# Reordering of the setup phase on the tensor and vector engines: clock warm-up, correction and base matmuls, output bias assembly

A Trainium2 kernel in raw Bass, reviewed for correctness before it was run.

## The reference

~~~python
import numpy as np
import jax
import jax.numpy as jnp
def _softmax(x, axis=-1):
    return jax.nn.softmax(x, axis=axis)
def _gelu(x):
    return jax.nn.gelu(x, approximate=True)
def _silu(x):
    return jax.nn.silu(x)
def _sigmoid(x):
    return jax.nn.sigmoid(x)
def _layernorm(x, axis=-1, eps=1e-05):
    m = jnp.mean(x, axis=axis, keepdims=True)
    v = jnp.var(x, axis=axis, keepdims=True)
    return (x - m) / jnp.sqrt(v + eps)
def _scatter_add(tgt, idx, src, axis=0):
    return tgt.at[idx].add(src)
def _segment_sum(src, seg, n):
    return jax.ops.segment_sum(src, seg, n)
kernel_name = 'mk_seq_postln_d1_jaxref_r8_70a1f8'
def setup_inputs(seed: int=0):
    np.random.seed(seed)
    _w = jnp.asarray
    def _L0_attn_setup():
        import jax, jax.numpy as jnp
        import numpy as np
        LN_EPS = 1e-05
        key = jax.random.key(seed)
        ks = jax.random.split(key, 5)
        B, S, E, H = (4, 128, 128, 16)
        sd = E ** (-0.5)
        return {'x': jax.random.normal(ks[0], (B, S, E), jnp.float32), 'Wq': jax.random.normal(ks[1], (E, E), jnp.float32) * sd, 'Wk': jax.random.normal(ks[2], (E, E), jnp.float32) * sd, 'Wv': jax.random.normal(ks[3], (E, E), jnp.float32) * sd, 'bias_table': jax.random.normal(ks[4], (2 * S - 1, H), jnp.float32) * 0.02, 'ln_gamma': jnp.ones((E,), jnp.float32), 'ln_beta': jnp.zeros((E,), jnp.float32)}
    _L0_attn_in = _L0_attn_setup()
    def _L0_ffn_setup():
        import jax, jax.numpy as jnp
        import numpy as np
        B, T, D, FF, E, TOP_K = (8, 256, 128, 512, 8, 2)
        key = jax.random.key(seed)
        kx, kr, k1, k2 = jax.random.split(key, 4)
        x = jax.random.normal(kx, (B, T, D), dtype=jnp.float32)
        Wr = jax.random.normal(kr, (E, D), dtype=jnp.float32) * 0.02
        W1 = jax.random.normal(k1, (E, D, FF), dtype=jnp.float32) * 0.02
        W2 = jax.random.normal(k2, (E, FF, D), dtype=jnp.float32) * 0.02
        return {'x': x, 'Wr': Wr, 'W1': W1, 'W2': W2}
    _L0_ffn_in = _L0_ffn_setup()
    _d = {'L0_attn_x': _L0_attn_in['x'], 'L0_attn_Wq': _L0_attn_in['Wq'], 'L0_attn_Wk': _L0_attn_in['Wk'], 'L0_attn_Wv': _L0_attn_in['Wv'], 'L0_attn_bias_table': _L0_attn_in['bias_table'], 'L0_attn_ln_gamma': _L0_attn_in['ln_gamma'], 'L0_attn_ln_beta': _L0_attn_in['ln_beta'], 'L0_ffn_Wr': _L0_ffn_in['Wr'], 'L0_ffn_W1': _L0_ffn_in['W1'], 'L0_ffn_W2': _L0_ffn_in['W2']}
    _x0 = _d['L0_attn_x']
    _d['L0_attn_x'] = jax.random.normal(jax.random.fold_in(jax.random.key(seed), 1), (2, 1024, 128), dtype=_x0.dtype)
    del _x0
    return _d
def reference(L0_attn_x, L0_attn_Wq, L0_attn_Wk, L0_attn_Wv, L0_attn_bias_table, L0_attn_ln_gamma, L0_attn_ln_beta, L0_ffn_Wr, L0_ffn_W1, L0_ffn_W2):
    def _L0_attn_ref(x, Wq, Wk, Wv, bias_table, ln_gamma, ln_beta):
        import jax, jax.numpy as jnp
        import numpy as np
        LN_EPS = 1e-05
        B, S, E = x.shape
        H = bias_table.shape[1]
        d = E // H
        scale = E ** (-0.5)
        q = (x @ Wq.T).reshape(B, S, H, d).transpose(0, 2, 1, 3)
        k = (x @ Wk.T).reshape(B, S, H, d).transpose(0, 2, 1, 3)
        v = (x @ Wv.T).reshape(B, S, H, d).transpose(0, 2, 1, 3)
        attn = jax.nn.softmax(jnp.einsum('bhsd,bhtd->bhst', q, k) * scale, axis=-1)
        rel_idx = jnp.arange(S)[:, None] - jnp.arange(S)[None, :] + (S - 1)
        rel_bias = bias_table[rel_idx].transpose(2, 0, 1)
        attn = attn + rel_bias[None]
        out = jnp.einsum('bhst,bhtd->bhsd', attn, v)
        out = out.transpose(0, 2, 1, 3).reshape(B, S, E)
        mu = out.mean(-1, keepdims=True)
        var = out.var(-1, keepdims=True)
        out = (out - mu) * jax.lax.rsqrt(var + LN_EPS) * ln_gamma + ln_beta
        return out
    def _L0_ffn_ref(x, Wr, W1, W2):
        import jax, jax.numpy as jnp
        import numpy as np
        B, T, D, FF, E, TOP_K = (8, 256, 128, 512, 8, 2)
        Bs, Ts, Ds = x.shape
        Ne = Wr.shape[0]
        xf = x.reshape(-1, Ds)
        N = xf.shape[0]
        logits = xf @ Wr.T
        topk_vals, topk_idx = jax.lax.top_k(logits, TOP_K)
        w = jax.nn.softmax(topk_vals.astype(jnp.float32), axis=-1).astype(x.dtype)
        idx_flat = topk_idx.reshape(-1)
        w_flat = w.reshape(-1)
        sort_idx = jnp.argsort(idx_flat)
        rev = sort_idx // TOP_K
        sw = w_flat[sort_idx]
        perm = xf[rev]
        S = perm.shape[0]
        chunks = perm.reshape(Ne, S // Ne, Ds)
        h = jax.nn.gelu(jnp.einsum('ecd,edf->ecf', chunks, W1), approximate=False)
        eo = jnp.einsum('ecf,efd->ecd', h, W2).reshape(S, Ds)
        out = jnp.zeros((N, Ds), dtype=x.dtype).at[rev].add(eo * sw[:, None])
        return out.reshape(Bs, Ts, Ds)
    x = L0_attn_x
    x = _layernorm(x + _L0_attn_ref(x, L0_attn_Wq, L0_attn_Wk, L0_attn_Wv, L0_attn_bias_table, L0_attn_ln_gamma, L0_attn_ln_beta), axis=-1)
    x = _layernorm(x + _L0_ffn_ref(x, L0_ffn_Wr, L0_ffn_W1, L0_ffn_W2), axis=-1)
    return x
_drawn_inputs = setup_inputs
def setup_inputs(seed=0):
    import zlib
    import numpy as np
    out = dict(_drawn_inputs(seed))
    spreads = {'L0_attn_ln_gamma': (1.0, 0.2), 'L0_attn_ln_beta': (0.0, 0.1)}
    factors = {}
    for name, (base, spread) in spreads.items():
        noise = np.random.default_rng([zlib.crc32(name.encode()), seed]).standard_normal(out[name].shape)
        drawn = base * np.exp(spread * noise) if base else spread * noise
        out[name] = jnp.asarray(drawn.astype(out[name].dtype))
    for name, factor in factors.items():
        out[name] = (out[name] * factor).astype(out[name].dtype)
    return out
~~~

## The kernel before

This version passed the check below.

Parts that the change does not touch are left out, as marked.

~~~python
from contextlib import ExitStack
import numpy as np
import concourse.bass as bass
from concourse import mybir
F32 = mybir.dt.float32
BF16 = mybir.dt.bfloat16
I32 = mybir.dt.int32
U32 = mybir.dt.uint32
ALU = mybir.AluOpType
ACT = mybir.ActivationFunctionType
AX_X = mybir.AxisListType.X
P = 128
B, S, E = 2, 1024, 128
H = 16
D = E // H
N = B * S
NT = N // P
TABLE = 255
SCALE = float(E) ** -0.5
LN_EPS = 1e-5
NE, FF = 8, 512
CHUNK = 2 * N // NE
FC = FF // P
Q_PARTS = [0, 0, 0, 1, 1, 2]
K_PARTS = [0, 1, 2, 0, 1, 0]
ROWS = D * len(Q_PARTS)
MROWS = 3
HROWS = 64
KROWS = ROWS + MROWS
PAIRS = H // 2
HALF = 512
GH = 4
NG = H // GH
KC = S // P
UNITS = B * (S // HALF) * NG
GROUP = 3
TILES = [(c, hh) for c in range(KC) for hh in range(GH)]
GROUPS = [TILES[i:i + GROUP] for i in range(0, len(TILES), GROUP)]
GPU = len(GROUPS)
RING = 4
ITER_UNITS = NG
ITERS = UNITS // ITER_UNITS
GPI = GPU * ITER_UNITS
ST = HALF // P
VW = 32
ROWF = E + 1
UNIT_DMAS = 5
ROUTE_UNIT = 1
ZROWS = 4
V_ITER = 15
CONST_STEPS = 22
SAFE = 36.0
def build(nc, x_rows, x_t, w_qkv_t, bias_toeplitz, bias_last, gamma, beta, wr_t, w1, w2, out):
    ctx = ExitStack()
    with ctx:
        def sb(name, shape, dt=F32):
            return ctx.enter_context(nc.sbuf_tensor(name, shape, dt))
        def psum(name, shape, dt=F32):
            return ctx.enter_context(nc.psum_tensor(name, shape, dt))
        def sem(name):
            return ctx.enter_context(nc.semaphore(name))
        q_op = nc.dram_tensor("q_op", (B, PAIRS, 2, KROWS, S), BF16, kind="Internal").ap()
        k_op = nc.dram_tensor("k_op", (B, PAIRS, 2, KROWS, S), BF16, kind="Internal").ap()
        by_rank = nc.dram_tensor("by_rank", (NE * N, ROWF), F32, kind="Internal").ap()
        by_slot = nc.dram_tensor("by_slot", (2 * N, E), F32, kind="Internal").ap()
# ... lines 66 to 69 left out
        is_safe = sb("is_safe", [1, 1], I32)
        row_max = sb("row_max", [P, GH * KC])
        neg_max = sb("neg_max", [GH * KC, 2, P])
        max_part = sb("max_part", [GH * KC, MROWS, P], BF16)
        xt_sb = sb("xt_sb", [P, N])
        wqkv_sb = sb("wqkv_sb", [P, 3 * E])
        part = [sb(f"part{j}", [P, 2, N], BF16) for j in range(3)]
        resid = sb("resid", [P, 2, HALF])
        v_aug = sb("v_aug", [P, B * KC, H * VW])
        toep = sb("toep", [P, H, 2 * P])
        last_bc = sb("last_bc", [P, E])
        gamma_bc = sb("gamma_bc", [P, E])
        beta_bc = sb("beta_bc", [P, E])
        xb = sb("xb", [P, NT, E])
        wr_sb = sb("wr_sb", [P, NE])
        wr_c = sb("wr_c", [P, NE])
        ident = sb("ident", [P, P])
        ones = sb("ones", [P, P])
        tri = sb("tri", [P, P], BF16)
        ones_bf = sb("ones_bf", [P, P], BF16)
        pad_rows = sb("pad_rows", [B * PAIRS * 2, 2, HALF], BF16)
        zero_fill = sb("zero_fill", [P, ZROWS * ROWF])
        vsum = sb("vsum", [P, B, 3, E])
        ubase = sb("ubase", [P, B, 3, E])
        corr_t = sb("corr_t", [P, B * NG, 2 * P])
        bias_out = sb("bias_out", [P, NT, E])
        q_g = [sb(f"q_g{i}", [P, 2, HALF], BF16) for i in range(2)]
        k_g = [sb(f"k_g{i}", [P, 2, S], BF16) for i in range(2)]
        v_g = [sb(f"v_g{i}", [P, KC, GH * VW]) for i in range(2)]
        probs = sb("probs", [P, RING, GROUP, HALF])
        out_t = [sb(f"out_t{i}", [P, HALF]) for i in range(2)]
# ... lines 101 to 159 left out
        part1_ready = sem("part1_ready")
        resid_ready = sem("resid_ready")
        part2_ready = sem("part2_ready")
        part3_ready = sem("part3_ready")
# ... lines 164 to 177 left out
        v_copied = sem("v_copied")
        vsum_ready = sem("vsum_ready")
        base_ready = sem("base_ready")
        corr_ready = sem("corr_ready")
        corr_copied = sem("corr_copied")
# ... lines 183 to 232 left out
        SETUP_SLOTS = [scores[i // 3][:, i % 3, :] for i in range(6)] + [bank[0][:], bank[1][:]]
# ... lines 234 to 246 left out
        def _(sp):
# ... lines 248 to 251 left out
            sp.dma_start(toep[:], bias_toeplitz).then_inc(aux_loaded[0], 16)
            sp.dma_start(last_bc[:], bias_last.broadcast_to([P, E])).then_inc(aux_loaded[4], 16)
            for j, ready in enumerate((part1_ready, part2_ready, part3_ready)):
                sp.wait_ge(ready, 4)
# ... lines 256 to 261 left out
            with sp.Fori(0, B) as b:
                sp.wait_ge(batch_stored, b + 1)
                settle(sp)
                with sp.Fori(0, S // HALF) as half:
                    for g in range(NG):
                        i = g % 2
                        sp.wait_ge(unit_done, sp.snap(b * (NG * S // HALF) + half * NG + g + 1))
                        qs = bass.ds(half * HALF, HALF)
                        for a in range(2):
# ... lines 271 to 273 left out
                            sp.dma_start(q_g[i][rows, :, :], q_op[bass.ds(b, 1), 2 * g:2 * g + 2, a, :, qs]
                                         .rearrange("o p r s -> r (o p) s")).then_inc(operands_loaded[i], 16)
                        sp.dma_start(v_g[i][:], v_aug[:, bass.ds(b * KC, KC), g * GH * VW:(g + 1) * GH * VW]
                                     ).then_inc(operands_loaded[i], 16)
            with sp.Fori(0, NE // 2) as c2:
# ... lines 279 to 299 left out
        def _(pool):
# ... lines 301 to 307 left out
            for i, op in enumerate((q_op, k_op)):
                pool.dma_start(op.rearrange("b p a r s -> (b p a) r s")[:, ROWS:KROWS, :]
                               .rearrange("x r (h s) -> x (r h) s", s=HALF),
                               pad_rows[:, i:i + 1, :].broadcast_to([B * PAIRS * 2, MROWS * S // HALF, HALF])
                               ).then_inc(pads_stored, 16)
            step(nc.gpsimd.memset(ones[:], 1.0))
            step(nc.gpsimd.memset(ident[:], 0.0))
            step(nc.gpsimd.memset(ones_bf[:], 1.0))
# ... lines 316 to 324 left out
            va = v_aug[:].rearrange("p c (h w) -> p c h w", w=VW)
            step(nc.gpsimd.memset(va[:, 0:KC, :, D:VW], 0.0))
            step(nc.gpsimd.memset(va[:, KC:, :, D:VW], 0.0))
            pool.wait_ge(const_step, 14)
            step(nc.gpsimd.memset(va[:, :, :, D:D + 1], 1.0))
            step(nc.gpsimd.memset(expo[:], -0.5))
            step(nc.gpsimd.iota(iota8[:], pattern=[[0, ST], [1, NE]], base=0, channel_multiplier=0,
                                allow_small_or_imprecise_dtypes=True))
            step(nc.gpsimd.iota(ids[:], pattern=[[1, 2], [2 * P, NT]], base=0, channel_multiplier=2))
            step(nc.gpsimd.iota(slot_j[:], pattern=[[P, 4 * NE]], base=0, channel_multiplier=1,
                                allow_small_or_imprecise_dtypes=True))
            step(nc.gpsimd.memset(carry[:], 0.0))
            step(nc.gpsimd.memset(carry_bf[:], 0.0))
# ... lines 338 to 346 left out
            pool.dma_start(xb[:], x_rows.rearrange("(t p) d -> p t d", p=P)).then_inc(aux_loaded[1], 16)
            pool.dma_start(gamma_bc[:], gamma.broadcast_to([P, E])).then_inc(aux_loaded[2], 16)
            pool.dma_start(beta_bc[:], beta.broadcast_to([P, E])).then_inc(aux_loaded[3], 16)
            pool.wait_ge(aux_loaded[1], 16)
            pool.wait_ge(aux_loaded[3], 16)
            nc.gpsimd.tensor_tensor(xb[:], xb[:], beta_bc[:].unsqueeze(1).broadcast_to([P, NT, E]), ALU.add
                                    ).then_inc(xb_ready, 1)
            fill = by_rank.rearrange("(p f r) d -> p f (r d)", p=P, r=ZROWS)
            n_fill = fill.shape[1]
            for i in range(2):
                pool.wait_ge(operands_loaded[i], 2 * UNIT_DMAS * 16)
                pool.dma_start(fill[:, i * n_fill // 2:(i + 1) * n_fill // 2, :],
                               zero_fill[:].unsqueeze(1).broadcast_to([P, n_fill // 2, ZROWS * ROWF])
                               ).then_inc(rank_zeroed, 16)
            pool.sem_inc(pay_free, 1)
# ... lines 362 to 370 left out
            G_ITER = 5
# ... lines 372 to 403 left out
            def scatter(i, c):
                for t in range(4):
                    pool.indirect_dma_start(out=by_slot, in_=y_g[i][:, t, :], in_offset=None,
                                            out_offset=bass.IndirectOffsetOnAxis(ap=sidx[i][:, t:t + 1], axis=0)
                                            ).then_inc(slots_sent[i], 16)
            def work_off(i, c, base, turned=True, ahead=True):
                if turned:
                    pool.wait_ge(xg_turned, c + 2)
# ... lines 412 to 451 left out
        def _(act):
            act.dma_start(wr_sb[:], wr_t).then_inc(aux_loaded[5], 16)
            for i in range(9):
                if i < 8:
                    act.wait_ge(proj_ready, i + 1)
                    nc.scalar.copy(piece(0, i), SETUP_SLOTS[i]).then_inc(part1_ready, 1)
                if i > 0:
                    act.wait_ge(resid_ready, i)
                    nc.scalar.copy(piece(1, i - 1), resid[:, (i - 1) % 2, :]).then_inc(part2_ready, 1)
            for i in range(4):
                act.wait_ge(v_ready, i + 1)
                nc.scalar.copy(v_aug[:, 4 * i:4 * i + 4, :].rearrange("p c (h w) -> p c h w", w=VW)[:, :, :, 0:D],
                               SETUP_SLOTS[i].rearrange("p (c h d) -> p c h d", c=4, d=D)).then_inc(v_copied, 1)
            for n in range(B * NG):
                act.wait_ge(corr_ready, n + 1)
                nc.scalar.copy(corr_t[:, n, :], bank[n % 2][:, 0:2 * P]).then_inc(corr_copied, 1)
            act.wait_ge(safe_known, 1)
            with act.If(act.value_load(is_safe[:]) == 0):
# ... lines 470 to 472 left out
                with act.Fori(0, B) as b:
                    for g in range(NG):
                        for a in range(2):
                            rows = slice(a * HROWS, a * HROWS + KROWS)
                            for op, to in ((k_op, max_k), (q_op, max_q)):
                                act.dma_start(to[rows, :, :],
                                              op[bass.ds(b, 1), 2 * g:2 * g + 2, a].rearrange("o p r s -> r (o p) s")
                                              ).then_inc(max_loaded, 16)
                        act.wait_ge(max_split, act.snap(b * NG + g + 1))
                        for j in range(MROWS):
                            act.dma_start(q_op[bass.ds(b, 1), 2 * g:2 * g + 2, :, ROWS + j, :]
                                          .rearrange("o p a (t s) -> (o p a) t s", s=P),
                                          max_part[:, j, :]).then_inc(max_stored, 16)
                        act.wait_ge(max_stored, act.snap(b * (NG * MROWS * 16) + (g + 1) * MROWS * 16))
                    settle(act)
                for i in range(2):
                    for a in range(2):
                        act.dma_start(q_g[i][a * HROWS:a * HROWS + KROWS, :, :],
                                      q_op[0, 2 * i:2 * i + 2, a, :, 0:HALF].rearrange("p r s -> r p s")
                                      ).then_inc(max_loaded, 16)
                act.wait_ge(max_loaded, B * NG * 64 + 64)
            act.sem_inc(maxima_known, 1)
            with act.Fori(0, ITERS) as it:
                for n in range(GPI):
                    size = len(GROUPS[n % GPU])
                    act.wait_ge(scores_ready, act.snap(it * GPI + n + 1))
                    nc.scalar.activation(probs[:, n % RING, 0:size, :], scores[n % 2][:, 0:size, :], ACT.Exp,
                                         scale=SCALE).then_inc(probs_ready, 1)
            act.wait_ge(gap_ready, 1)
            nc.scalar.activation(e_gap[:], gap[:], ACT.Exp).then_inc(e_ready, 1)
            act.wait_ge(const_step, CONST_STEPS)
            nc.scalar.activation(act_spare[:], ones[:, 0:1], ACT.Gelu)
            with act.Fori(0, NE // 2) as c2:
                for i in range(2):
                    for f in range(FC):
                        act.wait_ge(hidden_ready, act.snap(c2 * (2 * FC) + i * FC + f + 1))
                        nc.scalar.activation(h_t[i][:, f, :], SETUP_SLOTS[f], ACT.Gelu).then_inc(gelu_done, 1)
            act.wait_ge(weights_ready, 1)
            for q in range(4):
                act.wait_ge(slots_loaded[q], 16)
                for t in range(ST * q, ST * (q + 1)):
                    ins = nc.scalar.activation(slots[:, t, 0:E], slots[:, t, 0:E], ACT.Identity,
                                               scale=w_pair[:, 0, t:t + 1])
                ins.then_inc(slot0_weighted, 1)
            for q in range(4):
                act.wait_ge(shift_ready, q + 1)
                for t in range(ST * q, ST * (q + 1) if q < 3 else NT - ST // 2):
                    ins = nc.scalar.activation(x1_all[:, t, :], x1_all[:, t, :], ACT.Identity,
                                               bias=shift[:, t:t + 1], scale=rstd[:, t:t + 1])
                ins.then_inc(out_ready, 1)
        @block.tensor
        def _(pe):
            pe.sem_inc(unit_done, 2)
            pe.sem_inc(chunk_done, 2)
            pe.wait_ge(wx_loaded[4], 16)
            def keep_clock_up(n):
                for _ in range(n):
                    nc.tensor.matmul(bank[1][:], ones_bf[:], part[0][:, 0, 0:HALF], start=True, stop=True)
            for i in range(8):
                b, t, th = i // 4, i % 2, i // 2 % 2
                if t == 0:
                    pe.wait_ge(wx_loaded[2 * b + th], 16)
                tok = b * S + th * HALF
                nc.tensor.matmul(SETUP_SLOTS[i], wqkv_sb[:, t * E:(t + 1) * E], xt_sb[:, tok:tok + HALF],
                                 start=True, stop=True).then_inc(proj_ready, 1)
            for i in range(4):
                pe.wait_ge(resid_ready, i + 1)
                for c in range(4):
                    tok = (4 * i + c) * P
                    last = nc.tensor.matmul(SETUP_SLOTS[i][:, c * E:(c + 1) * E], xt_sb[:, tok:tok + P],
                                            wqkv_sb[:, 2 * E:3 * E], start=True, stop=True)
                last.then_inc(v_ready, 1)
            pe.wait_ge(const_step, CONST_STEPS)
            pe.wait_ge(aux_loaded[0], 16)
            pe.wait_ge(aux_loaded[5], 16)
            for b in range(B):
                for g in range(NG):
                    n = b * NG + g
                    if n == 0:
                        pe.wait_ge(resid_ready, 8)
                    if g == 0:
                        pe.wait_ge(v_copied, 2 * (b + 1))
                    if n == NG:
                        pe.wait_ge(bound_ready, 1)
                        nc.tensor.matmul(SETUP_SLOTS[4][0:1, 0:P], bound[:], ident[:], start=True, stop=True
                                         ).then_inc(bound_turned, 1)
                    if n >= 2:
                        pe.wait_ge(corr_copied, n - 1)
                    if n == NG + 2:
                        for bb in range(B):
                            pe.wait_ge(vsum_ready, bb + 1)
                            last = nc.tensor.matmul(SETUP_SLOTS[2 + 3 * bb][:, 0:3 * E], ones[:],
                                                    vsum[:, bb].rearrange("p k e -> p (k e)"), start=True, stop=True)
                        last = nc.tensor.matmul(SETUP_SLOTS[5][:, 3 * E:3 * E + NE], ones[:], wr_sb[:],
                                                start=True, stop=True)
                        last.then_inc(base_ready, 1)
                    for kc, cols in ((KC - 1, slice(0, 2 * P)), (KC - 2, slice(P, 2 * P))):
                        for hh in range(GH):
                            h = GH * g + hh
                            last = nc.tensor.matmul(bank[n % 2][32 * hh:32 * hh + VW, 0:cols.stop - cols.start],
                                                    v_aug[:, b * KC + kc, h * VW:(h + 1) * VW], toep[:, h, cols],
                                                    start=(kc == KC - 1), stop=(kc == KC - 2))
                    last.then_inc(corr_ready, 1)
            for b in range(B):
                pe.wait_ge(corr_copied, NG * (b + 1))
                if b == 1:
                    pe.wait_ge(safe_known, 1)
                for g in range(NG):
                    for st in range(2):
                        last = nc.tensor.transpose(scores[b][:, st, g * P:(g + 1) * P],
                                                   corr_t[:, b * NG + g, st * P:(st + 1) * P], ident[:])
                last.then_inc(corr_turned, 1)
            keep_clock_up(14)
            pe.wait_ge(bias_ready, 2)
            pe.wait_ge(wr_centred, 1)
            def score_group(n, i, k, u):
                if k == 0:
                    pe.wait_ge(operands_loaded[i], u)
                for j, (c, hh) in enumerate(GROUPS[k]):
                    pair, a = hh // 2, hh % 2
                    rows = slice(a * HROWS, (a + 1) * HROWS)
                    last = nc.tensor.matmul(scores[n % 2][:, j, :], k_g[i][rows, pair, c * P:(c + 1) * P],
                                            q_g[i][rows, pair, :], start=True, stop=True)
                last.then_inc(scores_ready, 1)
            def value_group(n, i, k):
                for j, (c, hh) in enumerate(GROUPS[k]):
                    last = nc.tensor.matmul(bank[i][32 * hh:32 * hh + VW, :], v_g[i][:, c, hh * VW:(hh + 1) * VW],
                                            probs[:, n % RING, j, :], start=(c == 0), stop=(c == KC - 1))
                if k == GPU - 1:
                    last.then_inc(unit_done, 1)
            def turn_outputs(u, it, wait):
                i = u % 2
                pe.wait_ge(out_copied, wait)
                for st in range(ST):
                    last = nc.tensor.transpose(bank[i][:, st * P:(st + 1) * P], out_t[i][:, st * P:(st + 1) * P],
                                               ident[:])
                last.then_inc(out_turned, 1)
            def turn_y(it, units_read):
                pe.wait_ge(y_ln_ready, it + 1)
                pe.wait_ge(out_read, units_read + 1)
                for t in range(ST):
                    last = nc.tensor.transpose(bank[0][:, t * P:(t + 1) * P], y_ln[:, t, :], ident[:])
                last.then_inc(y_ln_turned, 1)
            def route_logits(it):
                pe.wait_ge(y_ln_t_copied, it + 1)
                for t in range(ST):
                    last = nc.tensor.matmul(bank[0][:, t * NE:(t + 1) * NE], y_ln_t[:, t * P:(t + 1) * P], wr_c[:],
                                            start=True, stop=True)
                last.then_inc(logits_ready, 1)
            def route_ranks(it):
                pe.wait_ge(mask_ready, it + 1)
                for t in range(ST):
                    o = bank[0][:, t * NE:(t + 1) * NE]
                    nc.tensor.matmul(o, ones_bf[:], carry_bf[:], start=True, stop=False)
                    for s in range(t):
                        nc.tensor.matmul(o, ones_bf[:], mask[:, s, :], start=False, stop=False)
                    last = nc.tensor.matmul(o, tri[:], mask[:, t, :], start=False, stop=True)
                last.then_inc(ranks_ready, 1)
            def unit(u, it, hooks=(), ahead=True):
                i = u % 2
                hooks = dict(hooks)
                for k in range(GPU):
                    n = u * GPU + k
# ... lines 636 to 651 left out
            with pe.If(pe.value_load(is_safe[:]) == 0):
                with pe.Fori(0, B * NG) as n:
                    pe.wait_ge(max_loaded, pe.snap(n * 64 + 64))
                    for j in range(GH * KC):
                        pair, a, st = j // KC // 2, j // KC % 2, j % KC
                        rows = slice(a * HROWS, a * HROWS + ROWS)
                        pe.wait_ge(max_taken, pe.snap(n * (GH * KC) + j + 1))
                        for c in range(2):
                            last = nc.tensor.matmul(scores[j % 2][:, c, :], max_q[rows, pair, st * P:(st + 1) * P],
                                                    max_k[rows, pair, c * HALF:(c + 1) * HALF], start=True, stop=True)
                        last.then_inc(max_scores, 1)
                    pe.wait_ge(max_taken, pe.snap(n * (GH * KC) + GH * KC + 2))
                    nc.tensor.transpose(bank[0][0:GH * KC, 0:P], row_max[:], ident[:]).then_inc(max_turned, 1)
            pe.wait_ge(operands_loaded[0], UNIT_DMAS * 16)
            pe.wait_ge(maxima_known, 1)
            for k in range(2):
                for_k = GROUPS[k]
                for j, (c, hh) in enumerate(for_k):
                    pair, a = hh // 2, hh % 2
                    rows = slice(a * HROWS, (a + 1) * HROWS)
                    last = nc.tensor.matmul(scores[k][:, j, :], k_g[0][rows, pair, c * P:(c + 1) * P],
                                            q_g[0][rows, pair, :], start=True, stop=True)
                last.then_inc(scores_ready, 1)
            unit(0, 0)
# ... lines 676 to 690 left out
            pe.wait_ge(rows_ready, ITERS)
            nc.tensor.matmul(bank[0][:, 0:NE], ones_bf[:], carry_bf[:], start=True, stop=True).then_inc(counts_ready, 1)
            def turn_rows(i, c, n):
                pe.wait_ge(gathered[i], n)
                for t in range(4):
                    last = nc.tensor.transpose(bank[i][:, t * P:(t + 1) * P], xg[i][:, t, 0:E], ident[:])
                last.then_inc(xg_turned, 1)
            def first_product(i, c, n):
                pe.wait_ge(w_loaded[i], n)
                pe.wait_ge(xg_copied, c + 1)
                for f in range(FC):
                    nc.tensor.matmul(SETUP_SLOTS[f], w1_g[i][:, f * P:(f + 1) * P], xg_t[i], start=True, stop=True
                                     ).then_inc(hidden_ready, 1)
            def second_product(i, c, n):
                pe.wait_ge(gelu_done, n)
                for f in range(FC):
                    last = nc.tensor.matmul(SETUP_SLOTS[4], w2_g[i][:, f, :], h_t[i][:, f, :],
                                            start=(f == 0), stop=(f == FC - 1))
                last.then_inc(chunk_done, 1)
            def turn_out(c):
                pe.wait_ge(y_copied, c + 1)
                for t in range(4):
                    last = nc.tensor.transpose(SETUP_SLOTS[5][:, t * P:(t + 1) * P], y_t[:, t * P:(t + 1) * P], ident[:])
                last.then_inc(y_turned, 1)
            def chunk(i, c, last=False):
# ... lines 716 to 723 left out
            pe.wait_ge(slots_known, 1)
            pe.wait_ge(rows_sent, UNITS // NG * 2 * ST * 16)
            keep_clock_up(16)
            turn_rows(0, 0, 64)
            first_product(0, 0, 32)
            with pe.Fori(0, NE // 2 - 1) as c2:
                for i in range(2):
                    chunk(i, pe.snap(c2 * 2 + i))
            chunk(0, NE - 2)
            chunk(1, NE - 1, last=True)
        @block.vector
        def _(dve):
            dve.sem_inc(out_read, 1)
            dve.sem_inc(ranks_read, 1)
            steps = [0]
            def own(ins, base=0):
                steps[0] += 1
                ins.then_inc(v_step, 1)
                dve.wait_ge(v_step, base + steps[0])
            for i in range(9):
                if i < 8:
                    dve.wait_ge(part1_ready, i + 1)
                    if i >= 2:
                        dve.wait_ge(part3_ready, i - 1)
                    nc.vector.tensor_tensor(resid[:, i % 2, :], SETUP_SLOTS[i], piece(0, i), ALU.subtract
                                            ).then_inc(resid_ready, 1)
                if i > 0:
                    dve.wait_ge(part2_ready, i)
                    nc.vector.tensor_tensor(piece(2, i - 1), resid[:, (i - 1) % 2, :], piece(1, i - 1), ALU.subtract
                                            ).then_inc(part3_ready, 1)
            for t in range(2):
                ins = nc.vector.tensor_reduce(qk_max[:, t:t + 1], part[0][:, t, :], AX_X, ALU.max,
                                              apply_absolute_value=True)
            own(ins)
            nc.vector.tensor_tensor(bound[:], qk_max[:, 0:1], qk_max[:, 1:2], ALU.mult).then_inc(bound_ready, 1)
            dve.wait_ge(const_step, CONST_STEPS)
            for b in range(B):
                dve.wait_ge(v_copied, 2 * (b + 1))
                va = v_aug[:, b * KC:(b + 1) * KC, :].rearrange("p c (h w) -> p h w c", w=VW)
                vs = [vsum[:, b, k].rearrange("p (h d) -> p h d", d=D) for k in range(3)]
                own(nc.vector.tensor_reduce(vs[0], va[:, :, 0:D, 0:KC - 2], AX_X, ALU.add))
                own(nc.vector.tensor_tensor(vs[1], vs[0], va[:, :, 0:D, KC - 2], ALU.add))
                nc.vector.tensor_tensor(vs[2], vs[1], va[:, :, 0:D, KC - 1], ALU.add).then_inc(vsum_ready, 1)
            dve.wait_ge(bound_turned, 1)
            own(nc.vector.tensor_reduce(head_bound[:], SETUP_SLOTS[4][0:1, 0:P].rearrange("p (h d) -> p h d", d=D),
                                        AX_X, ALU.add))
            own(nc.vector.tensor_reduce(bound_max[:], head_bound[:], AX_X, ALU.max))
            nc.vector.tensor_scalar(is_safe[:], bound_max[:], SAFE / (SCALE * 1.01), None, ALU.is_le
                                    ).then_inc(safe_known, 1)
            dve.wait_ge(base_ready, 1)
            dve.wait_ge(aux_loaded[4], 16)
            nc.vector.scalar_tensor_tensor(out=wr_c[:], in0=SETUP_SLOTS[5][:, 3 * E:3 * E + NE], scalar=-1.0 / E,
                                           in1=wr_sb[:], op0=ALU.mult, op1=ALU.add).then_inc(wr_centred, 1)
            for b in range(B):
                own(nc.vector.tensor_tensor(ubase[:, b], SETUP_SLOTS[2 + 3 * b][:, 0:3 * E].rearrange("p (k e) -> p k e", k=3),
                                            last_bc[:].unsqueeze(1).broadcast_to([P, 3, E]), ALU.mult))
            for b in range(B):
                ins = nc.vector.tensor_copy(bias_out[:, b * KC + 2:(b + 1) * KC, :],
                                            ubase[:, b, 2:3, :].broadcast_to([P, KC - 2, E]))
            own(ins)
            for b in range(B):
                dve.wait_ge(corr_turned, b + 1)
                nc.vector.tensor_tensor(
                    bias_out[:, b * KC:b * KC + 2, :].rearrange("p t (h d) -> p t h d", d=D),
                    scores[b][:, 0:2, :].rearrange("p t (h w) -> p t h w", w=VW)[:, :, :, 0:D],
                    ubase[:, b, 0:2, :].rearrange("p t (h d) -> p t h d", d=D), ALU.add).then_inc(bias_ready, 1)
            dve.sem_inc(max_taken, 2)
            dve.wait_ge(safe_known, 1)
            with dve.If(dve.value_load(is_safe[:]) == 0):
                with dve.Fori(0, B * NG) as n:
                    for j in range(GH * KC):
                        dve.wait_ge(max_scores, dve.snap(n * (GH * KC) + j + 1))
                        nc.vector.tensor_reduce(row_max[:, j:j + 1], scores[j % 2][:, 0:2, :].rearrange("p c s -> p (c s)"),
                                                AX_X, ALU.max).then_inc(max_taken, 1)
                    dve.wait_ge(max_turned, dve.snap(n + 1))
                    nc.vector.tensor_scalar(neg_max[:, 0, :], bank[0][0:GH * KC, 0:P], -1.0, None, ALU.mult
                                            ).then_inc(max_step, 1)
                    dve.wait_ge(max_step, dve.snap(n * 4 + 1))
                    nc.vector.tensor_copy(max_part[:, 0, :], neg_max[:, 0, :]).then_inc(max_step, 1)
                    dve.wait_ge(max_step, dve.snap(n * 4 + 2))
                    nc.vector.tensor_tensor(neg_max[:, 1, :], neg_max[:, 0, :], max_part[:, 0, :], ALU.subtract
                                            ).then_inc(max_step, 1)
                    dve.wait_ge(max_step, dve.snap(n * 4 + 3))
                    nc.vector.tensor_copy(max_part[:, 1, :], neg_max[:, 1, :]).then_inc(max_step, 1)
                    dve.wait_ge(max_step, dve.snap(n * 4 + 4))
                    nc.vector.tensor_tensor(max_part[:, 2, :], neg_max[:, 1, :], max_part[:, 1, :], ALU.subtract
                                            ).then_inc(max_split, 1)
            def read_unit(u, it):
                i = u % 2
                dve.wait_ge(unit_done, it * ITER_UNITS + u + 3)
                nc.vector.tensor_copy(out_t[i][:], bank[i][:]).then_inc(out_copied, 1)
                dve.wait_ge(out_turned, it * ITER_UNITS + u + 1)
                turned = bank[i][:].rearrange("p (t h w) -> p t h w", t=ST, w=VW)
                own(nc.vector.reciprocal(rden[:], turned[:, :, :, D]), base[0])
                nc.vector.tensor_tensor(
                    attn[:, :, u * GH * D:(u + 1) * GH * D].rearrange("p t (h d) -> p t h d", d=D),
                    turned[:, :, :, 0:D], rden[:].unsqueeze(3).broadcast_to([P, ST, GH, D]), ALU.mult
                ).then_inc(out_read, 1)
            base = [0]
            def statistics(src, n, at=0):
                for t in range(n):
                    ins = nc.vector.bn_stats(stats[:, at + t, :], src(t))
                own(ins, base[0])
                settle(dve)
                for t in range(n):
                    ins = nc.vector.bn_aggr(mv[:, at + t, :], stats[:, at + t, :])
                ins.then_inc(var_ready, 1)
            def normalise(out_ap, src, n, at=0):
                for t in range(n):
                    ins = nc.vector.tensor_scalar(out_ap(t), src(t), mv[:, at + t, 0:1], rstd[:, at + t:at + t + 1],
                                                  ALU.subtract, ALU.mult)
                return ins
            def first_norm(it):
                dve.wait_ge(out_read, it * ITER_UNITS + ITER_UNITS + 1)
                own(nc.vector.tensor_tensor(attn[:], attn[:], bias_out[:, bass.ds(it * ST, ST), :], ALU.add), base[0])
                statistics(lambda t: attn[:, t, :], ST)
                dve.wait_ge(var_ready, it * 2 + 1)
# ... lines 841 to 859 left out
            def route(it):
# ... lines 861 to 870 left out
                nc.vector.tensor_tensor(vals[:, :, bass.ds(it * ST, ST)], top8[:, :, 0:2].rearrange("p t k -> p k t"),
                                        rstd[:, 0:ST].unsqueeze(1).broadcast_to([P, 2, ST]), ALU.mult)
                own(nc.vector.tensor_copy(idx_f[:], idx8[:, :, 0:2].rearrange("p t k -> p k t")), base[0])
                for k in range(2):
                    ins = nc.vector.tensor_tensor(onehot[:, k], iota8[:],
                                                  idx_f[:, k].unsqueeze(2).broadcast_to([P, ST, NE]), ALU.is_equal)
                own(ins, base[0])
                nc.vector.tensor_tensor(mask[:], onehot[:, 0], onehot[:, 1], ALU.add).then_inc(mask_ready, 1)
# ... lines 879 to 932 left out
            def copy_y(i, c, first=False):
                dve.wait_ge(chunk_done, c + 3)
                nc.vector.tensor_copy(y_t, SETUP_SLOTS[4]).then_inc(y_copied, 1)
                dve.wait_ge(y_turned, c + 1)
                if not first:
                    dve.wait_ge(slots_sent[i], c * 32 - 32 * i)
                nc.vector.tensor_copy(y_g[i], SETUP_SLOTS[5].rearrange("p (t d) -> p t d", d=E)).then_inc(y_ready, 1)
            copy_rows(0, 0)
            for c in range(2):
                copy_rows(1 - c, c + 1)
                copy_y(c, c, first=True)
            with dve.Fori(1, NE // 2 - 1) as c2:
                for i in range(2):
# ... lines 946 to 968 left out
_SHAPES = [("out_0_dram", (N, E))]
def kernel(**inputs):
# ... lines 971 to 989 left out
    args = [nc.dram_tensor(n, a.shape, mybir.dt.from_np(a.dtype), kind="ExternalInput").ap() for n, a in arrays.items()]
    out = nc.dram_tensor("out_y", (N, E), F32, kind="ExternalOutput").ap()
# ... lines 992 to 995 left out
~~~

## The change

The change shortens the path from the projections to the first score matmuls. The array is warmed by four dummy matmuls before the correction products, replacing fourteen after the transposes. The base sums over `vsum` and `wr_sb` are taken out of the middle of the correction loop and issued behind its products. On the vector engine the two bias tiles that gate `bias_ready` are computed first, and the plain broadcast into the rest of `bias_out` follows.

~~~diff
--- before.py
+++ after.py
@@ -542,8 +542,10 @@
                     last = nc.tensor.matmul(SETUP_SLOTS[i][:, c * E:(c + 1) * E], xt_sb[:, tok:tok + P],
                                             wqkv_sb[:, 2 * E:3 * E], start=True, stop=True)
                 last.then_inc(v_ready, 1)
             pe.wait_ge(const_step, CONST_STEPS)
+            pe.wait_ge(resid_ready, 8)
+            keep_clock_up(4)
             pe.wait_ge(aux_loaded[0], 16)
             pe.wait_ge(aux_loaded[5], 16)
             for b in range(B):
                 for g in range(NG):
@@ -557,23 +559,22 @@
                         nc.tensor.matmul(SETUP_SLOTS[4][0:1, 0:P], bound[:], ident[:], start=True, stop=True
                                          ).then_inc(bound_turned, 1)
                     if n >= 2:
                         pe.wait_ge(corr_copied, n - 1)
-                    if n == NG + 2:
-                        for bb in range(B):
-                            pe.wait_ge(vsum_ready, bb + 1)
-                            last = nc.tensor.matmul(SETUP_SLOTS[2 + 3 * bb][:, 0:3 * E], ones[:],
-                                                    vsum[:, bb].rearrange("p k e -> p (k e)"), start=True, stop=True)
-                        last = nc.tensor.matmul(SETUP_SLOTS[5][:, 3 * E:3 * E + NE], ones[:], wr_sb[:],
-                                                start=True, stop=True)
-                        last.then_inc(base_ready, 1)
                     for kc, cols in ((KC - 1, slice(0, 2 * P)), (KC - 2, slice(P, 2 * P))):
                         for hh in range(GH):
                             h = GH * g + hh
                             last = nc.tensor.matmul(bank[n % 2][32 * hh:32 * hh + VW, 0:cols.stop - cols.start],
                                                     v_aug[:, b * KC + kc, h * VW:(h + 1) * VW], toep[:, h, cols],
                                                     start=(kc == KC - 1), stop=(kc == KC - 2))
                     last.then_inc(corr_ready, 1)
+                for bb in range(B):
+                    pe.wait_ge(vsum_ready, bb + 1)
+                    last = nc.tensor.matmul(SETUP_SLOTS[2 + 3 * bb][:, 0:3 * E], ones[:],
+                                            vsum[:, bb].rearrange("p k e -> p (k e)"), start=True, stop=True)
+                last = nc.tensor.matmul(SETUP_SLOTS[5][:, 3 * E:3 * E + NE], ones[:], wr_sb[:],
+                                        start=True, stop=True)
+                last.then_inc(base_ready, 1)
             for b in range(B):
                 pe.wait_ge(corr_copied, NG * (b + 1))
                 if b == 1:
                     pe.wait_ge(safe_known, 1)
@@ -581,9 +582,8 @@
                     for st in range(2):
                         last = nc.tensor.transpose(scores[b][:, st, g * P:(g + 1) * P],
                                                    corr_t[:, b * NG + g, st * P:(st + 1) * P], ident[:])
                 last.then_inc(corr_turned, 1)
-            keep_clock_up(14)
             pe.wait_ge(bias_ready, 2)
             pe.wait_ge(wr_centred, 1)
             def score_group(n, i, k, u):
                 if k == 0:
@@ -777,17 +777,17 @@
             for b in range(B):
                 own(nc.vector.tensor_tensor(ubase[:, b], SETUP_SLOTS[2 + 3 * b][:, 0:3 * E].rearrange("p (k e) -> p k e", k=3),
                                             last_bc[:].unsqueeze(1).broadcast_to([P, 3, E]), ALU.mult))
             for b in range(B):
-                ins = nc.vector.tensor_copy(bias_out[:, b * KC + 2:(b + 1) * KC, :],
-                                            ubase[:, b, 2:3, :].broadcast_to([P, KC - 2, E]))
-            own(ins)
-            for b in range(B):
                 dve.wait_ge(corr_turned, b + 1)
                 nc.vector.tensor_tensor(
                     bias_out[:, b * KC:b * KC + 2, :].rearrange("p t (h d) -> p t h d", d=D),
                     scores[b][:, 0:2, :].rearrange("p t (h w) -> p t h w", w=VW)[:, :, :, 0:D],
                     ubase[:, b, 0:2, :].rearrange("p t (h d) -> p t h d", d=D), ALU.add).then_inc(bias_ready, 1)
+            for b in range(B):
+                ins = nc.vector.tensor_copy(bias_out[:, b * KC + 2:(b + 1) * KC, :],
+                                            ubase[:, b, 2:3, :].broadcast_to([P, KC - 2, E]))
+            own(ins)
             dve.sem_inc(max_taken, 2)
             dve.wait_ge(safe_known, 1)
             with dve.If(dve.value_load(is_safe[:]) == 0):
                 with dve.Fori(0, B * NG) as n:
~~~

## The check

The check is the build for the chip, then a run in the instruction-level simulator with its race detector on. The run must end, and the outputs must be finite and agree with the reference within bounds. The ways it can end:

A. it passes
B. a data race: two accesses to the same memory (SBUF, PSUM or DRAM) that nothing orders, a PSUM bank conflict among them
C. a semaphore race: a wait that different increments can meet, or an increment or clear that is not ordered with a wait and can change what the wait sees
D. deadlock or hang: instructions wait on each other for ever, whether the build finds the cycle, the simulator stops, or the run times out
E. NaN or inf turns up in an output or on the way
F. wrong values: finite, but they differ from the reference by more than the check allows
G. a read of memory that was never written or still holds another tile's data, or an access out of bounds
H. the build refuses the kernel: no space, an operand or instruction that the hardware rules do not allow, or a check of the builder such as low-precision accumulation
I. the chip stops the program with an error

## The review, before the run

**Base matmuls, SETUP_SLOTS[2] and [5] (least trusted).** The old block sat under `if n == NG + 2`, so it ran once.

The new `for bb in range(B):` has the indentation of `for g in range(NG):`. It is therefore still inside `for b in range(B):`, and the whole block, `last.then_inc(base_ready, 1)` included, runs twice: after n=3 and again after n=7.

- First pass (b=0): it waits for `vsum_ready` 1 and 2. These need `v_copied` 4, which ACT reaches before its first correction copy, and all four `v_ready` increments are already issued. There is no hang. Slot 2 was last read by ACT's v copy i=2. The PE has passed `corr_copied` 2 by then, and those copies follow all v copies on ACT. Slot 5 was released by `resid_ready` 8. After this pass `base_ready` is 1.
- n=4: the PE transposes `bound` and increments `bound_turned`. DVE runs two small reductions and `is_safe`, then meets `dve.wait_ge(base_ready, 1)`, which the first pass already satisfied. It reads `SETUP_SLOTS[5][:, 3 * E:3 * E + NE]` for `wr_c`, then slots 2 and 5 for `ubase`.
- Second pass (b=1): after the n=4..7 products the PE writes slots 2 and 5 again. From n=4 on its waits are `bound_ready`, `v_copied` 4, `corr_copied` 3 to 6, and `vsum_ready` 1 and 2. `bound_ready`, `v_copied` and `vsum_ready` are signalled before DVE's reads. ACT's correction copies depend only on `corr_ready`. The first PE waits that show later DVE progress are `safe_known` and `bias_ready`, both after the rewrite, and `safe_known` itself precedes the reads.

So nothing orders DVE's reads of slots 2 and 5 before the PE's second write. Nothing orders them after it either, since the wait asks for 1 and not 2. The rewritten values are identical (`ones`, `vsum` and `wr_sb` do not change), so arithmetic would hide the fault. It is still a PE write against a DVE read of one PSUM bank and the same partitions. By the Trainium skill's PSUM page, such an overlap is a bank collision even when the addresses differ.

Four groups of eight fp32 matmuls, interleaved with ACT copies, probably put the second write well after the reads. A detector that follows happens-before should report it regardless of that distance.

**Semaphore `base_ready`.** It has two increments, both from the PE in order, and one wait for 1. Reaching 2 breaks no wait in the visible code. The fault is the buffer, not the count.

**Warm-up into bank[1].** Bank[1] is SETUP_SLOTS[7]. DVE waits for `part1_ready` 8 before the subtraction that gives `resid_ready` 8, so both readers of slot 7 are done. The same chain covers ACT's write of `part[0]`. `const_step` covers `ones_bf`. The n=1 corrections follow on the PE and start with `start=True`. Safe.

**Dropping keep_clock_up(14).** It only wrote bank[1] as a dummy, so no consumer is lost.

**Correction turns.** The transposes use `scores[b][:, 0:2]`, slots 0, 1, 3 and 4. Slot 4's bound reader is covered by `safe_known` for b=1. Slots 2 and 5 are not touched there.

**Bias order on DVE.** Both `ubase` writes are waited by `own` before the bias additions. The broadcast copies write tiles 2..7 of each batch, disjoint from tiles 0..1, and `own(ins)` follows them. `first_norm` reads much later on the same engine.

**`bias_ready` before score groups.** Its second increment follows every DVE read of slots 0 to 5 made before the `is_safe` branch on that engine, so the later score writes are guarded against those reads. The `v_step` total is unchanged, so `base` counts hold.

**Shapes, dtypes, numerics.** The operands are those of the earlier version; only their order and count changed.

Chances: A 8%, B 84%, C 3%, D 2%, E 0.5%, F 1%, G 0.5%, H 0.5%, I 0.5%.

Forecast: B

## The result

The version failed with a data race.

~~~text
PsumBankConflict: PSUM bank conflict (core 0): PE WRITE(scores0) and the earlier DVE READ(scores0) both use PSUM bank 2, partitions 0-31, and nothing orders them: the earlier instruction is DVE instruction #30 and engine PE is only synchronized with DVE instructions through #25. Two engines may not access one 2048-byte PSUM bank within the same 32-partition quadrant at the same time, reads included and whether or not their bytes overlap (here partitions 0-127 on DVE and 0-127 on PE): the bank is one single-ported RAM per partition and the hardware does not arbitrate. On trn2 the NEFF runs to completion and NRT reports TRAINIUM_NC_ERROR_TYPE_PSUM_COLLISION (NRT_EXEC_COMPLETED_WITH_ERR, code 1004), a colliding read can return corrupted data and a colliding Activation or DVE write is mostly dropped; measured for every pairing of a PE write, an Activation read or write and a DVE read or write in one block, clean across quadrants and across banks. Order the two with a semaphore wait, or put them on different banks. (neuron-cc's scheduler fences such pairs, in a pass concourse does not run; Tile serializes the accesses to each PSUM bank.)
Prior Instruction I-2600 : DVE TensorTensor out=[dt.float32@ubase_set:[[768, 128], [1, 384]]] in=[dt.float32@scores0_set+1024:[[1536, 128], [1, 384]], dt.float32@last_bc_set:[[128, 128], [0, 3], [1, 128]]] op=AluOpType.mult  update:S[v_step]++1
Current Instruction I-1344 :  PE Matmult wait:S[vsum_ready]>=1 out=[dt.float32@scores0_set+1024:[[1536, 128], [1, 384]]] in=[dt.float32@vsum_set:[[768, 128], [1, 384]], dt.float32@ones_set:[[128, 128], [1, 128]]] start_tensor_calc=True stop_tensor_calc=True tile_size=(128, 128) tile_position=(0, 0) 
~~~

## The repair

A later version passed the same check. Against the failing version:

~~~diff
--- before.py
+++ after.py
@@ -561,25 +561,25 @@
                     if n >= 2:
                         pe.wait_ge(corr_copied, n - 1)
                     for kc, cols in ((KC - 1, slice(0, 2 * P)), (KC - 2, slice(P, 2 * P))):
                         for hh in range(GH):
                             h = GH * g + hh
                             last = nc.tensor.matmul(bank[n % 2][32 * hh:32 * hh + VW, 0:cols.stop - cols.start],
                                                     v_aug[:, b * KC + kc, h * VW:(h + 1) * VW], toep[:, h, cols],
                                                     start=(kc == KC - 1), stop=(kc == KC - 2))
                     last.then_inc(corr_ready, 1)
-                for bb in range(B):
-                    pe.wait_ge(vsum_ready, bb + 1)
-                    last = nc.tensor.matmul(SETUP_SLOTS[2 + 3 * bb][:, 0:3 * E], ones[:],
-                                            vsum[:, bb].rearrange("p k e -> p (k e)"), start=True, stop=True)
-                last = nc.tensor.matmul(SETUP_SLOTS[5][:, 3 * E:3 * E + NE], ones[:], wr_sb[:],
-                                        start=True, stop=True)
-                last.then_inc(base_ready, 1)
+            for bb in range(B):
+                pe.wait_ge(vsum_ready, bb + 1)
+                last = nc.tensor.matmul(SETUP_SLOTS[2 + 3 * bb][:, 0:3 * E], ones[:],
+                                        vsum[:, bb].rearrange("p k e -> p (k e)"), start=True, stop=True)
+            last = nc.tensor.matmul(SETUP_SLOTS[5][:, 3 * E:3 * E + NE], ones[:], wr_sb[:],
+                                    start=True, stop=True)
+            last.then_inc(base_ready, 1)
             for b in range(B):
                 pe.wait_ge(corr_copied, NG * (b + 1))
                 if b == 1:
                     pe.wait_ge(safe_known, 1)
                 for g in range(NG):
                     for st in range(2):
                         last = nc.tensor.transpose(scores[b][:, st, g * P:(g + 1) * P],
                                                    corr_t[:, b * NG + g, st * P:(st + 1) * P], ident[:])
                 last.then_inc(corr_turned, 1)
~~~

## Why

**The fault.** The change took the base matmuls out of `if n == NG + 2:`, which let them run once. It placed `for bb in range(B):` at the indentation of `for g in range(NG):`, still inside `for b in range(B):`. The block therefore runs after n = 3 (b = 0) and again after n = 7 (b = 1).

**Which write the message names.** The current instruction writes `scores0_set+1024` with `in=[dt.float32@vsum_set...]`. Each slot has 512 fp32 values, so offset 1024 is `scores[0][:, 2, :]`, which is `SETUP_SLOTS[2]`: the matmul with bb = 0. The prior instruction reads the same place into `ubase_set` with no offset, so it is the `ubase[:, 0]` multiply. That read stands behind `dve.wait_ge(base_ready, 1)`, which only a finished first pass can meet. A PE write that comes after the read must belong to the second pass.

**Why PE knows DVE only through #25.** Counting DVE compute instructions from 1 in the code as printed:

- 16 subtractions in the residual loop: #1 to #16
- two `qk_max` reductions and the `bound` product: #17 to #19
- three `vsum` instructions for each of two batches: #20 to #25
- `head_bound`, `bound_max`, `is_safe`: #26 to #28
- `wr_c`: #29
- `ubase[:, 0]`: #30

The second `vsum_ready` increment is #25, and PE consumed it in its first pass. Between the two passes PE waits on `bound_ready` (DVE #19), on `v_copied` and `corr_copied` (both from ACT), and on `vsum_ready` again. ACT waits on `safe_known` only after all its correction copies, so `corr_copied` carries no later DVE progress. The counts match "#30" and "#25" exactly.

**Order of events.** The first pass raises `base_ready` to 1. At n = 4 PE raises `bound_turned`, and DVE runs #26 to #30. PE finishes n = 4 to 7 and rewrites slot 2 without any wait that covers #30.

**The repair.** It only moves the indentation of the seven base lines one level out, behind the whole `for b` loop. The block then runs once, after n = 7, and `base_ready` is raised once.

This cures the fault, because the second write no longer exists. The visible PE writes that next reach slot 2 are the score groups. They stand behind `pe.wait_ge(bias_ready, 2)`, and DVE gives that increment after both `ubase` reads, each waited for by `own`.

DVE waiting longer at `base_ready` closes no cycle: the remaining correction products need ACT copies and DVE signals that were given earlier.

**What has nothing to do with it.** The added `pe.wait_ge(resid_ready, 8)` and `keep_clock_up(4)`, the removed `keep_clock_up(14)` and the moved `bias_out` copies all remain in the version that passed.

**What is not settled.** The second pass also rewrites slot 5, which `wr_c` (#29) and `ubase[:, 1]` read. By the same reasoning that pair is unordered, but the run stopped at slot 2, so it is not shown. Whether a wait for `base_ready` 2 on DVE, with the double pass kept, would also pass was not run.

## On a chip

It can do harm only if a PE write of the second pass overlaps a DVE read of the same bank in time. The Trainium skill's page "PSUM — Partial Sum Buffer" says such an overlap raises a collision error with status 1004 and that colliding reads mostly return wrong data. Without overlap the rewrite stores the same values, as the code shows; nothing shown measures how far apart the two run on a chip, and four groups of correction products lie between the passes.

## The review in hindsight

The forecast was right, and so was the place. The deciding step was reading the indentation as loop structure: the new block is "still inside `for b in range(B):`, and the whole block, `last.then_inc(base_ready, 1)` included, runs twice".

The review then listed every PE wait between the two passes and found that none covers DVE's reads of slots 2 and 5. The tool's "through #25" against "#30" confirms that list: the latest DVE signal PE had consumed was the second `vsum_ready`.

Two further judgements held. Identical rewritten values did not excuse the access, because the bank conflict concerns access and not content. The probable distance in time did not excuse it either, because the detector asks for an order. The parts it called safe, namely the warm-up, the dropped dummy matmuls and the bias order on DVE, all stayed in the passing version.

## What to carry to other kernels

When a block is taken out of a conditional inside nested loops, count how many times it runs at its new indentation, its semaphore increments included. A wait for 1 on a semaphore that is now raised twice guards only the first pass, so look for what orders the reader before the second write. Writing the same values again does not remove a PSUM bank conflict: list the writer's waits between the two passes and check that one of them covers the last read.
